# A change to a kernel

A Trainium2 kernel in raw Bass. Each change is traced through the code before it is run; then its result is given, and at the end why.

## The inputs

From the reference program:

~~~python
kernel_name = 'mk_adj_ffn_d1_adj_r2_d8fef7'
_drawn_inputs = setup_inputs
def setup_inputs(seed: int=0):
    np.random.seed(seed)
    _w = jnp.asarray
    def _rec_inputs():
        import jax
        import jax.numpy as jnp
        _gk = jax.random.key(seed)
        x = 7.22e-05 + 1 * jax.random.normal(jax.random.fold_in(_gk, 1), (128, 64, 256), jnp.float32)
        _a = jax.random.bernoulli(jax.random.fold_in(_gk, 2), 0.0625, (128, 64, 64))
        adj = _a.astype(jnp.int32)
        return (x, adj)
    x, adj = _rec_inputs()
    def _L0_gnn_setup():
        import jax, jax.numpy as jnp
        import numpy as np
        ALPHA = 0.2
        MASK_VAL = -1000000000.0
        key = jax.random.key(seed)
        k1, k2, k3, k4 = jax.random.split(key, 4)
        B, N, F_in, F_out = (8, 1024, 256, 256)
        h = jax.random.normal(k1, (B, N, F_in), dtype=jnp.float32)
        adj = jax.random.randint(k2, (B, N, N), 0, 2, dtype=jnp.int32)
        def xavier(k, shape, gain=1.414):
            fan_in, fan_out = (shape[0], shape[1])
            bound = gain * np.sqrt(6.0 / (fan_in + fan_out))
            return jax.random.uniform(k, shape, jnp.float32, -bound, bound)
        W = xavier(k3, (F_in, F_out))
        a = xavier(k4, (2 * F_out, 1))
        return {'h': h, 'adj': adj, 'W': W, 'a': a}
    _L0_gnn_all = _L0_gnn_setup()
    _L0_gnn_in = {k: v for k, v in _L0_gnn_all.items() if k in ('W', 'a')}
    del _L0_gnn_all
    def _L0_ffn_setup():
        import jax, jax.numpy as jnp
        import numpy as np
        B, S, D = (2, 1024, 256)
        E, H, TOP_K = (8, 512, 2)
        SCALE = 1.0
        key = jax.random.key(seed)
        ks = jax.random.split(key, 7)
        s = lambda fan_in: 1.0 / np.sqrt(fan_in)
        return {'x': jax.random.normal(ks[0], (B, S, D), dtype=jnp.float32), 'gate_w': jax.random.normal(ks[1], (E, D), dtype=jnp.float32) * s(D), 'w1': jax.random.normal(ks[2], (E, H, D), dtype=jnp.float32) * s(D), 'w2': jax.random.normal(ks[3], (E, D, H), dtype=jnp.float32) * s(H), 'sg_gate': jax.random.normal(ks[4], (H, D), dtype=jnp.float32) * s(D), 'sg_up': jax.random.normal(ks[5], (H, D), dtype=jnp.float32) * s(D), 'sg_down': jax.random.normal(ks[6], (D, H), dtype=jnp.float32) * s(H)}
    _L0_ffn_all = _L0_ffn_setup()
    _L0_ffn_in = {k: v for k, v in _L0_ffn_all.items() if k in ('gate_w', 'w1', 'w2', 'sg_gate', 'sg_up', 'sg_down')}
    del _L0_ffn_all
    return {'x': x, 'adj': adj, 'L0_gnn_W': _L0_gnn_in['W'], 'L0_gnn_a': _L0_gnn_in['a'], 'L0_ffn_gate_w': _L0_ffn_in['gate_w'], 'L0_ffn_w1': _L0_ffn_in['w1'], 'L0_ffn_w2': _L0_ffn_in['w2'], 'L0_ffn_sg_gate': _L0_ffn_in['sg_gate'], 'L0_ffn_sg_up': _L0_ffn_in['sg_up'], 'L0_ffn_sg_down': _L0_ffn_in['sg_down']}
def setup_inputs(seed=0):
    import zlib
    import numpy as np
    out = dict(_drawn_inputs(seed))
    spreads = {}
    factors = {}
    for name, (base, spread) in spreads.items():
        noise = np.random.default_rng([zlib.crc32(name.encode()), seed]).standard_normal(out[name].shape)
        drawn = base * np.exp(spread * noise) if base else spread * noise
        out[name] = jnp.asarray(drawn.astype(out[name].dtype))
    for name, factor in factors.items():
        out[name] = (out[name] * factor).astype(out[name].dtype)
    return out
~~~

## The kernel

This version passes the check below. Parts that the changes do not touch are left out, as marked.

~~~python
from contextlib import ExitStack
import concourse.bass as bass
from concourse import mybir
ALU = mybir.AluOpType
ACT = mybir.ActivationFunctionType
AX = mybir.AxisListType
F32 = mybir.dt.float32
F32R = mybir.dt.float32r
BF16 = mybir.dt.bfloat16
I32 = mybir.dt.int32
U32 = mybir.dt.uint32
P = 128
# ... lines 13 to 15 left out
def inside(n, count):
    return not isinstance(n, int) or 0 <= n < count
def through(g, par, each):
    return (g + (2 - par)) * each
def hold(eng, sem):
    eng.sem_inc(sem, 1)
class Chain:
    def __init__(self, eng, sem, done):
        self.eng, self.sem, self.value = eng, sem, done
    def step(self, ins):
        ins.then_inc(self.sem, 1)
        self.value = self.value + 1
    def wait(self):
        self.eng.wait_ge(self.sem, self.value)
def wait_if(eng, sem, value):
    if not isinstance(value, int) or value > 0:
        eng.wait_ge(sem, value)
def gat_moe(nc, x, adj, W, a, gate_wT, experts, shared, out):
    T, D = x.shape
    N = adj.shape[1]
    E = gate_wT.shape[2]
    KD = D // P
    GT = 4
    TG = GT * P
    NG = T // TG
    H = 512
    KH = H // P
    WC = KD * H
    REG = T + P
    NB = 2 * T // P + E
    ST_L, ST_OH, ST_POS, ST = 0, GT * E, 3 * GT * E, 3 * GT * E + 2 * GT
# ... lines 47 to 49 left out
    y_dram = nc.dram_tensor("expert_rows", [NB * P, D], F32, kind="Internal").ap()
    with ExitStack() as top:
        def sem(name):
# ... lines 53 to 62 stand in the diff
        part_a(nc, top, sem, locals())
        part_b(nc, top, sem, locals())
        part_c(nc, top, sem, locals())
def part_a(nc, top, sem, v):
    x, adj, W, a, gate_wT = v["x"], v["adj"], v["W"], v["a"], v["gate_wT"]
    T, D, N, E, KD, GT, TG, NG = (v[k] for k in ("T", "D", "N", "E", "KD", "GT", "TG", "NG"))
    REG, NB, WC = v["REG"], v["NB"], v["WC"]
# ... lines 70 to 75 stand in the diff
        def sb(name, shape, dt=F32):
            return ctx.enter_context(nc.sbuf_tensor(name, shape, dt))
# ... lines 78 to 82 left out
        before = sb("before", [P, P], BF16)
# ... lines 84 to 87 left out
        half = sb("half", [P, GT])
# ... lines 89 to 91 left out
        jrow = sb("jrow", [P, NB])
        jrow128 = sb("jrow128", [P, NB])
# ... lines 94 to 97 left out
        gw = sb("gw", [P, KD, E])
        x_sb = sb("x_sb", [P, 2, GT, D])
# ... lines 100 to 103 left out
        mv1 = sb("mv1", [P, 2, GT, 2])
        mv2 = sb("mv2", [P, 2, GT, 2])
        var_eps1 = sb("var_eps1", [P, GT])
        var_eps2 = sb("var_eps2", [P, GT])
        rstd1 = sb("rstd1", [P, 2, GT])
        rstd2 = sb("rstd2", [P, 2, GT])
        shift1 = sb("shift1", [P, 2, GT])
        shift2 = sb("shift2", [P, 2, GT])
        prod1 = sb("prod1", [P, GT])
        prod2 = sb("prod2", [P, GT])
        xn = sb("xn", [P, GT, D])
# ... lines 115 to 131 left out
        xn2 = sb("xn2", [P, 2, GT, D])
        xn2T = sb("xn2T", [P, 2, KD, TG])
# ... lines 134 to 144 left out
        tiles_i = sb("tiles_i", [P, E], I32)
# ... lines 146 to 158 stand in the diff
        ps_P = psum("ps_P", [P, GT, P])
        ps_Z = psum("ps_Z", [P, 2, 2 * D])
        E_SC = ps_P[:].rearrange("p t i -> p (t i)")[:, 0:GT * N]
        E_L, E_R, E_TOT = (ps_E[:, n * GT * E:(n + 1) * GT * E] for n in range(3))
        E_TOT = E_TOT[:, 0:E]
        names = ("a_const a_const2 a_wload a_wext mv1_ready ln1_ready xn_ready xnT_ready xnT_copied wh_ready "
# ... lines 165 to 171 stand in the diff
            S[n] = [sem(n + "_even"), sem(n + "_odd")]
        x_g = x.rearrange("(g t p) d -> p g t d", p=P, t=GT)
        adj_g = adj.rearrange("(g t p) j -> p g t j", p=P, t=GT)
        x2_g = x2_dram.rearrange("(g t p) d -> p g t d", p=P, t=GT)
# ... lines 176 to 188 stand in the diff
            sp.dma_start(w_ext[:, :, 0:D], W.rearrange("(k p) f -> p k f", p=P)).then_inc(S["a_wload"], 16)
            sp.dma_start(a_rows[:], a.rearrange("(o s f) u -> o s (f u)", o=1, s=2).to_broadcast([P, 2, D])).then_inc(S["a_wload"], 16)
            for g in range(2):
                sp.dma_start(x_sb[:, g], one(x_g, g)).then_inc(S["a_xin"][g], 32)
            sp.dma_start(gw[:], gate_wT).then_inc(S["a_wload"], 16)
            for g in range(2):
                sp.dma_start(adj_sb[:, g], one(adj_g, g)).then_inc(S["a_adjin"][g], 32)
                sp.dma_start(x_again[:, g], one(x_g, g)).then_inc(S["a_again"][g], 32)
            def body(i, par):
                if inside(i + 4, NG):
                    sp.wait_ge(S["xn_ready"], i + 3)
                    sp.dma_start(x_sb[:, par], one(x_g, i + 4)).then_inc(S["a_xin"][par], 32)
                if inside(i + 3, NG) and inside(i + 1, NG):
                    sp.wait_ge(S["centred_ready"], i + 2)
                    sp.dma_start(adj_sb[:, 1 - par], one(adj_g, i + 3)).then_inc(S["a_adjin"][1 - par], 32)
                if inside(i - 1, NG):
                    sp.wait_ge(S["xn2T_copied"], i)
                    sp.dma_start(one(xT_dram, i - 1), xn2T[:, 1 - par]).then_inc(S["xT_stored"][1 - par], 32)
                if inside(i, NG):
                    sp.wait_ge(S["mv2_ready"], i + 1)
# ... lines 209 to 215 stand in the diff
        @block.gpsimd
        def _(pool):
            ch = Chain(pool, S["c_psetup"], 0)
# ... lines 219 to 243 left out
            def layer_norm(g, par, mv, var_eps, rstd, prod, shift, c, ready, used, mv_ready):
                ch = Chain(pool, S[c], g * 3)
                pool.wait_ge(S[mv_ready], g + 1)
                wait_if(pool, S[used], g - 1)
                hold(pool, S["pool_held"])
                ch.step(pool.tensor_scalar(var_eps[:], mv[:, par, :, 1], EPS, None, ALU.add))
                ch.wait()
                ch.step(pool.tensor_tensor(rstd[:, par], var_eps[:], half[:], ALU.pow))
                ch.wait()
                ch.step(pool.tensor_tensor(prod[:], mv[:, par, :, 0], rstd[:, par], ALU.mult))
                ch.wait()
# ... lines 255 to 262 stand in the diff
                    for s in range(2):
                        for t in range(GT):
                            c = s * GT + t
                            pool.indirect_dma_start(
                                out=regions, out_offset=bass.IndirectOffsetOnAxis(ap=scatter_row[:, par, c:c + 1], axis=0),
# ... lines 268 to 273 stand in the diff
                pool.indirect_dma_start(
                    out=regions, out_offset=bass.IndirectOffsetOnAxis(ap=pad_row[:, e:e + 1], axis=0),
                    in_=zero_rows[:], in_offset=None).then_inc(S["padded"], 16)
# ... lines 277 to 280 left out
        def _(act):
            def normed(g, par, dst, src, rstd, shift, ln_ready, ready):
                act.wait_ge(S[ln_ready], g + 1)
                for t in range(GT):
                    last = act.activation(dst[:, t], src[:, par, t], ACT.Identity,
                                          bias=shift[:, par, t:t + 1], scale=rstd[:, par, t:t + 1])
                last.then_inc(S[ready], 1)
            def body(i, par):
                X, Y, V, Q = i + 2, i + 1, i, i - 1
                hasX, hasY, hasV, hasQ = (inside(g, NG) for g in (X, Y, V, Q))
                if hasQ:
# ... lines 292 to 305 stand in the diff
                    wait_if(act, S["xT_stored"][1 - par], through(Q - 2, 1 - par, 16))
                    for k in range(KD):
                        last = act.copy(xn2T[:, 1 - par, k], ps_T[:, k])
# ... lines 309 to 322 left out
                if hasY:
                    act.wait_ge(S["probsT_ready"], Y + 1)
# ... lines 325 to 332 stand in the diff
            pe.wait_ge(S["a_wext"], 1)
# ... lines 334 to 354 stand in the diff
                    pe.matmul(E_SC, same_graph[:], ej_diag[:].rearrange("p t j -> p (t j)"),
                              start=True, stop=True).then_inc(S["score_ready"], 1)
                if hasV:
                    pe.wait_ge(S["probsT_copied"], V + 1)
                    for t in range(GT):
                        if t % 2 == 0:
                            wait_if(pe, S["relu_ready"], (V - 1) * 2 + (t // 2 + 1))
                        last = pe.matmul(ps_Z[:, t // 2, (t % 2) * D:(t % 2 + 1) * D], probsT[:, t], wh[:, par, t, 0:D],
# ... lines 363 to 375 stand in the diff
                    for t in range(1, GT):
                        pe.matmul(E_R[:, t * E:], ones_b[:], chosen[:, 0:(GT - t) * E], start=False, stop=(t == GT - 1))
# ... lines 378 to 383 stand in the diff
                        wait_if(pe, S["wh_copied"], X * GT + (t - 1))
                        for k in range(KD):
                            last = pe.matmul(ps_W[:, t % 2, 0:WX], xnT[:, k, t * P:(t + 1) * P], w_ext[:, k],
# ... lines 387 to 395 left out
        def _(dve):
# ... lines 397 to 414 left out
            ch.wait()
            dve.memset(wa_tmp[:, 0:1], 0.0).then_inc(S["a_wext"], 1)
            def spread(ap, n):
                return ap.unsqueeze(2).to_broadcast([P, GT, n])
            def stats(g, par):
                ch = Chain(dve, S["c_stats1"], g * GT)
                dve.wait_ge(S["a_xin"][par], through(g, par, 16))
                for t in range(GT):
                    ch.step(dve.bn_stats(stats1[:, t], x_sb[:, par, t]))
                ch.wait()
                wait_if(dve, S["ln1_ready"], g - 1)
                hold(dve, S["dve_held"])
                for t in range(GT):
                    last = dve.bn_aggr(mv1[:, par, t], stats1[:, t])
                last.then_inc(S["mv1_ready"], 1)
# ... lines 430 to 505 left out
            def place(g, par):
                ch = Chain(dve, S["c_pos"], g * 5)
                dve.wait_ge(S["c_rank"], (g + 1) * 8)
                dve.wait_ge(S["prefix_ready"], g + 1)
                ch.step(dve.tensor_tensor(pos_e[:].rearrange("p (t e) -> p t e", t=GT), E_R.rearrange("p (t e) -> p t e", t=GT),
                                          free_row[:].unsqueeze(1).to_broadcast([P, GT, E]), ALU.add))
                ch.wait()
                ch.step(dve.tensor_tensor(free_row[:], free_row[:], E_TOT, ALU.add))
                ch.step(dve.tensor_tensor(pos_tmp[:], stash[:, ST_OH:ST_POS].rearrange("p (s c) -> p s c", s=2),
                                          pos_e[:].unsqueeze(1).to_broadcast([P, 2, GT * E]), ALU.mult))
                ch.wait()
                ch.step(dve.tensor_reduce(stash[:, ST_POS:ST], pos_tmp[:].rearrange("p s (t e) -> p (s t) e", e=E), AX.X, ALU.add))
                ch.wait()
                wait_if(dve, S["scattered"][par], through(g - 2, par, 16 * 2 * GT))
                dve.tensor_copy(scatter_row[:, par], stash[:, ST_POS:ST]).then_inc(S["rows_ready"], 1)
                if isinstance(g, int):
                    dst = stash_all[:, g]
                else:
                    dst = stash_all[:, bass.ds(g, 1)].rearrange("p o c -> p (o c)")
# ... lines 525 to 542 stand in the diff
                    softmax_out(Y)
            rounds(dve, body)
            ch = Chain(dve, S["c_mid"], 0)
            def do(ins):
                ch.step(ins)
                ch.wait()
            do(dve.tensor_tensor(count[:], free_row[:], exp_base[:], ALU.subtract))
            do(dve.tensor_scalar(pad_f[:], free_row[:], lane[:, 0:1], None, ALU.add))
            dve.tensor_copy(pad_row[:], pad_f[:]).then_inc(S["pad_ready"], 1)
# ... lines 552 to 558 left out
            end_tile = sums[:, 3]
            do(dve.tensor_tensor(first_tile[:], end_tile, tiles[:], ALU.subtract))
            do(dve.scalar_tensor_tensor(out=offset[:], in0=first_tile[:], scalar=-float(P), in1=exp_base[:], op0=ALU.mult, op1=ALU.add))
            b = [t[:].rearrange("p (j e) -> p j e", e=E) for t in big]
            def by_e(ap):
# ... lines 564 to 609 stand in the diff
        xT_hi = sb("xT_hi", [P, 2, KD, P], F32R)
        xT_lo = sb("xT_lo", [P, 2, KD, P], F32R)
        hid = sb("hid", [P, 2, H])
# ... lines 613 to 624 stand in the diff
        block = ctx.enter_context(nc.Block())
        EARLY = 8
        def steps(eng, body, by_weights=False):
# ... lines 628 to 644 left out
        def _(sp):
# ... lines 646 to 648 left out
            def body(j, slot):
# ... lines 650 to 653 left out
                if inside(j - 2, NB):
                    sp.wait_ge(S["y_copied"], j - 1)
                    row = (j - 2) * P
                    dst = y_dram[row:row + P] if isinstance(j, int) else y_dram[bass.ds(row, P)]
# ... lines 658 to 676 stand in the diff
                if e + 2 < E:
                    pool.wait_ge(S["w_split"], e + 1)
                    pool.dma_start(w_raw[:, e % 2], experts[:, e + 2]).then_inc(S["w_loaded"][e % 2], 16)
        @block.scalar
        def _(act):
            def body(j, slot):
# ... lines 683 to 686 left out
                if inside(j + 1, NB):
                    act.wait_ge(S["xT_ready"], j + 2)
                    act.copy(xT_hi[:, 1 - par].rearrange("p k t -> p (k t)"), ps_X[:, 0:D]).then_inc(S["xhi_ready"], 1)
                if inside(j - 1, NB):
# ... lines 691 to 697 stand in the diff
        def _(dve):
            def body(j, slot):
# ... lines 700 to 709 left out
                if inside(j - 2, NB):
                    dve.wait_ge(S["y_ready"], j - 1)
                    wait_if(dve, S["y_stored"][par], through(j - 4, par, 16))
                    dve.tensor_copy(y_sb[:, par], ps_Y[:, par, 0:D]).then_inc(S["y_copied"], 1)
# ... lines 714 to 719 stand in the diff
            def start(slot):
                return pe.snap(start_of[slot % 4], min_val=0, max_val=(E - 1) * 2 * WC)
            def body(j, slot, waiting=False):
# ... lines 723 to 728 left out
                    pe.wait_ge(S["w_split"], pe.value_load(tile_num[0:1, bass.ds(j, 1)], min_val=1, max_val=E))
# ... lines 730 to 748 left out
                if inside(j - 2, NB):
# ... lines 750 to 752 left out
                    for k in range(KH):
                        for lhs, rhs in ((hT_hi, w_hi), (hT_lo, w_hi), (hT_hi, w_lo)):
                            last = pe.matmul(ps_Y[:, par, 0:D], lhs[:, par, k], rhs[:, bass.ds(base2 + (WC + k * D), D)],
# ... lines 756 to 758 left out
                if inside(j + 1, NB):
                    pe.reg_load(start_of[(slot + 1) % 4], tile_exp[0:1, bass.ds(j + 1, 1)])
# ... lines 761 to 772 stand in the diff
        xT = sb("xT", [P, 2, KD, TG])
        xT_h = sb("xT_h", [P, 2, KD, TG], F32R)
        xT_l = sb("xT_l", [P, 2, KD, TG], F32R)
        x2_in = sb("x2_in", [P, 2, GT, D])
        gate = sb("gate", [P, 2, TG])
        hidT = sb("hidT", [P, 2, TG])
        hidT_h = sb("hidT_h", [P, 2, KH, TG], F32R)
        hidT_l = sb("hidT_l", [P, 2, KH, TG], F32R)
# ... lines 781 to 783 left out
        out_sb = sb("out_sb", [P, 2, GT, D])
        ps_G = psum("ps_G", [P, 2, TG])
# ... lines 786 to 792 stand in the diff
        x2_g = x2_dram.rearrange("(g t p) d -> p g t d", p=P, t=GT)
# ... lines 794 to 797 left out
        def rounds(eng, body):
            for g in range(4):
                body(g, g % 2)
            with eng.Fori(0, (NG - 6) // 2) as n:
                for u in range(2):
                    body(n * 2 + (4 + u), u)
            for g in range(NG - 2, NG + 1):
                body(g, g % 2)
# ... lines 806 to 827 left out
        def _(pool):
            def body(g, par):
                if inside(g, NG):
# ... lines 831 to 833 left out
                    for s in range(2):
                        for t in range(GT):
                            c = s * GT + t
                            pool.indirect_dma_start(
                                out=y_in[:, par, s, t], out_offset=None, in_=y_dram,
                                in_offset=bass.IndirectOffsetOnAxis(ap=rows_l[:, par, c:c + 1], axis=0)).then_inc(S["gathered"][par], 32)
# ... lines 840 to 845 stand in the diff
                act.wait_ge(S["xT_loaded"][par], through(g, par, 16))
                wait_if(act, S["up_ready"], (g - 1) * KH)
                act.copy(xT_h[:, par], xT[:, par]).then_inc(S["xhi_ready"], 1)
            split(0, 0)
            def body(g, par):
                if not inside(g, NG):
                    return
                for b in range(KH):
# ... lines 854 to 860 left out
                    if b == 1 and inside(g + 1, NG):
                        split(g + 1, 1 - par)
# ... lines 863 to 868 stand in the diff
            def split(g, par):
                dve.wait_ge(S["xhi_ready"], g + 1)
                wait_if(dve, S["up_ready"], (g - 1) * KH)
                dve.tensor_tensor(xT_l[:, par], xT[:, par], xT_h[:, par].bitcast(F32), ALU.subtract).then_inc(S["xlo_ready"], 1)
            split(0, 0)
            def tables(g, par):
                wait_if(dve, S["gathered"][par], through(g - 2, par, 16 * 2 * GT))
                wait_if(dve, S["out_ready"], (g - 1) * GT)
# ... lines 877 to 899 stand in the diff
                if inside(g, NG):
                    tables(g, par)
                    for b in range(KH):
                        dve.wait_ge(S["silu_ready"], g * KH + (b + 1))
                        dve.wait_ge(S["up_ready"], g * KH + (b + 1))
                        dve.tensor_tensor(hidT[:, b % 2], ps_U[:, b % 2], gate[:, b % 2], ALU.mult).then_inc(S["hid_ready"], 1)
                        dve.wait_ge(S["hhi_ready"], g * KH + (b + 1))
                        dve.tensor_tensor(hidT_l[:, par, b], hidT[:, b % 2], hidT_h[:, par, b].bitcast(F32),
# ... lines 908 to 915 stand in the diff
            pe.wait_ge(S["s_split"], 1)
            def up_product(dst, m, par, b):
                n = 0
# ... lines 919 to 950 stand in the diff
    import concourse.bacc as bacc
# ... lines 952 to 955 left out
    B, N, D = x.shape
    E, H, _ = arr("L0_ffn_w1").shape
    P_, KD, KH = 128, D // 128, H // 128
# ... lines 959 to 979 left out
~~~

## The check

Each version is built for the chip and then run in the instruction-level simulator with its race detector on. The run must end, and the outputs must be finite and agree with the reference within bounds. A version can fail by a data race, a semaphore race, a deadlock, NaN or inf, wrong values, a read of memory that it has not written, or a refusal by the build. The simulator fills memory that was never written with NaN and refuses most reads of bytes that still belong to an earlier tile.

## Change 1, to the kernel above

~~~diff
--- before.py
+++ after.py
@@ -53,10 +53,14 @@
             return top.enter_context(nc.semaphore(name))
         def keep(name, shape, dt=F32):
             return top.enter_context(nc.sbuf_tensor(name, shape, dt))
+        w_raw = keep("w_raw", [P, 2, 2 * WC])
+        w_first = (sem("w_first_even"), sem("w_first_odd"))
         ident = keep("ident", [P, P])
         stash_all = keep("stash_all", [P, NG, ST])
         tile_row = keep("tile_row", [P, NB], I32)
         tile_exp = keep("tile_exp", [P, NB], I32)
+        offset = keep("offset", [P, E])
+        gap = keep("gap", [P, NG, GT])
         tile_num = keep("tile_num", [P, NB], I32)
         row_of = keep("row_of", [P, NG, 2 * GT], U32)
         weight_of = keep("weight_of", [P, NG, 2 * GT])
@@ -70,6 +74,7 @@
     ST_L, ST_OH, ST_POS, ST = v["ST_L"], v["ST_OH"], v["ST_POS"], v["ST"]
     ident, stash_all, tile_row, tile_exp = v["ident"], v["stash_all"], v["tile_row"], v["tile_exp"]
     tile_num, row_of, weight_of = v["tile_num"], v["row_of"], v["weight_of"]
+    w_raw, w_first, experts, offset = v["w_raw"], v["w_first"], v["experts"], v["offset"]
     regions, x2_dram, xT_dram = v["regions"], v["x2_dram"], v["xT_dram"]
     WX = D + 2
     with ExitStack() as ctx:
@@ -146,13 +151,11 @@
         tiles = sb("tiles", [P, E])
         sums = sb("sums", [P, 4, E])
         first_tile = sb("first_tile", [P, E])
-        offset = sb("offset", [P, E])
+        offset_step = sb("offset_step", [P, E])
         pad_f = sb("pad_f", [P, E])
         pad_row = sb("pad_row", [P, E], U32)
-        big = [sb(f"big{i}", [P, NB * E]) for i in range(3)]
+        big = [sb(f"big{i}", [P, NB * E]) for i in range(2)]
         tab = sb("tab", [P, 4, NB])
-        v_top = sb("v_top", [P, NG, 2, GT])
-        small = sb("small", [P, 3, NG * GT])
         ps_T = psum("ps_T", [P, KD, TG])
         ps_W = psum("ps_W", [P, 2, 512])
         ps_E = psum("ps_E", [P, 512])
@@ -165,7 +168,7 @@
                  "wh_copied diag_ready score_ready score_read centred_ready exp_ready probs_ready probsT_ready "
                  "probsT_copied z_ready expz_ready relu_ready x2_ready mv2_ready ln2_ready "
                  "xn2_ready xn2T_ready xn2T_copied logits_ready chosen_ready prefix_ready "
-                 "rows_ready pad_ready padded gap_ready gapexp_ready "
+                 "rows_ready pad_ready padded "
                  "c_stats1 c_softmax c_probs c_elu c_rank c_pos c_mid c_ln1 c_ln2 c_setup c_psetup dve_held pool_held")
         S = {n: sem(n) for n in names.split()}
         for n in "a_xin a_again a_adjin x2_stored xT_stored scattered".split():
@@ -176,13 +179,13 @@
         def one(ap, g):
             return ap[:, g] if isinstance(g, int) else ap[:, bass.ds(g, 1)].rearrange("p o t d -> p (o t) d")
         block = ctx.enter_context(nc.Block())
-        def rounds(eng, body, ahead=2):
-            for i in range(-2, 4):
+        def rounds(eng, body):
+            for i in range(-3, 4):
                 body(i, i % 2)
-            with eng.Fori(0, (NG - 4 - ahead) // 2) as n:
+            with eng.Fori(0, (NG - 8) // 2) as n:
                 for u in range(2):
                     body(n * 2 + (4 + u), u)
-            for i in range(NG - ahead, NG + 2):
+            for i in range(NG - 4, NG + 2):
                 body(i, i % 2)
         @block.sync
         def _(sp):
@@ -209,7 +212,9 @@
                     sp.dma_start(one(x2_g, i), x2[:, par]).then_inc(S["x2_stored"][par], 32)
                 if inside(i + 2, NG) and inside(i, NG):
                     sp.dma_start(x_again[:, par], one(x_g, i + 2)).then_inc(S["a_again"][par], 32)
-            rounds(sp, body, 4)
+            rounds(sp, body)
+            for e in range(2):
+                sp.dma_start(w_raw[:, e], experts[:, e]).then_inc(w_first[e], 16)
             for par in range(2):
                 sp.wait_ge(S["x2_stored"][par], through(NG - 2 + par, par, 16))
                 sp.wait_ge(S["xT_stored"][par], through(NG - 2 + par, par, 16))
@@ -255,8 +260,6 @@
                 hold(pool, S["pool_held"])
                 pool.tensor_scalar(shift[:, par], prod[:], -1.0, None, ALU.mult).then_inc(S[ready], 1)
             def body(i, par):
-                if inside(i + 2, NG):
-                    layer_norm(i + 2, par, mv1, var_eps1, rstd1, prod1, shift1, "c_ln1", "ln1_ready", "xn_ready", "mv1_ready")
                 if inside(i - 2, NG):
                     pool.wait_ge(S["rows_ready"], i - 1)
                     hold(pool, S["pool_held"])
@@ -268,6 +271,8 @@
                                 in_=xn2[:, par, t, :], in_offset=None).then_inc(S["scattered"][par], 32)
                 if inside(i, NG):
                     layer_norm(i, par, mv2, var_eps2, rstd2, prod2, shift2, "c_ln2", "ln2_ready", "xn2_ready", "mv2_ready")
+                if inside(i + 3, NG):
+                    layer_norm(i + 3, 1 - par, mv1, var_eps1, rstd1, prod1, shift1, "c_ln1", "ln1_ready", "xn_ready", "mv1_ready")
             rounds(pool, body)
             pool.wait_ge(S["pad_ready"], 1)
             for e in range(E):
@@ -292,14 +297,14 @@
                     wait_if(act, S["xn2T_ready"], Q - 1)
                     wait_if(act, S["scattered"][1 - par], through(Q - 2, 1 - par, 16 * 2 * GT))
                     normed(Q, 1 - par, xn2[:, 1 - par], x2, rstd2, shift2, "ln2_ready", "xn2_ready")
-                if hasX:
-                    wait_if(act, S["xnT_ready"], X)
-                    normed(X, par, xn, x_sb, rstd1, shift1, "ln1_ready", "xn_ready")
                 if hasV:
                     for h in range(2):
                         act.wait_ge(S["z_ready"], V * 2 + (h + 1))
                         wait_if(act, S["x2_ready"], (V - 1) * 2 + (h + 1))
                         act.activation(exp_z[:, h], ps_Z[:, h], ACT.Exp).then_inc(S["expz_ready"], 1)
+                if hasX:
+                    wait_if(act, S["xnT_ready"], X)
+                    normed(X, par, xn, x_sb, rstd1, shift1, "ln1_ready", "xn_ready")
                 if hasQ:
                     act.wait_ge(S["xn2T_ready"], Q + 1)
                     wait_if(act, S["logits_ready"], Q - 1)
@@ -325,8 +330,6 @@
                     wait_if(act, S["z_ready"], Y * 2)
                     act.copy(probsT[:], ps_P[:]).then_inc(S["probsT_copied"], 1)
             rounds(act, body)
-            act.wait_ge(S["gap_ready"], 1)
-            act.activation(small[:, 1], small[:, 0], ACT.Exp).then_inc(S["gapexp_ready"], 1)
         @block.tensor
         def _(pe):
             pe.wait_ge(S["a_const"], 1)
@@ -334,21 +337,6 @@
             def body(i, par):
                 X, Y, V, Q, Z = i + 2, i + 1, i, i - 1, i - 2
                 hasX, hasY, hasV, hasQ, hasZ = (inside(g, NG) for g in (X, Y, V, Q, Z))
-                if hasZ:
-                    pe.wait_ge(S["xn2T_copied"], Z + 1)
-                    wait_if(pe, S["rows_ready"], Z)
-                    for t in range(GT):
-                        for k in range(KD):
-                            last = pe.matmul(E_L[:, t * E:(t + 1) * E], xn2T[:, par, k, t * P:(t + 1) * P], gw[:, k],
-                                             start=(k == 0), stop=(k == KD - 1))
-                    last.then_inc(S["logits_ready"], 1)
-                if hasQ:
-                    pe.wait_ge(S["xn2_ready"], Q + 1)
-                    pe.wait_ge(S["xnT_copied"], min(Q + 3, NG) if isinstance(Q, int) else Q + 3)
-                    for k in range(KD):
-                        for t in range(GT):
-                            last = pe.transpose(ps_T[:, k, t * P:(t + 1) * P], xn2[:, 1 - par, t, k * P:(k + 1) * P], ident[:])
-                    last.then_inc(S["xn2T_ready"], 1)
                 if hasY:
                     pe.wait_ge(S["diag_ready"], Y + 1)
                     wait_if(pe, S["probsT_copied"], Y)
@@ -363,13 +351,13 @@
                                          start=True, stop=True)
                         if t % 2 == 1:
                             last.then_inc(S["z_ready"], 1)
-                if hasX:
-                    pe.wait_ge(S["xn_ready"], X + 1)
-                    wait_if(pe, S["xn2T_copied"], X - 2)
+                if hasQ:
+                    pe.wait_ge(S["xn2_ready"], Q + 1)
+                    pe.wait_ge(S["xnT_copied"], min(Q + 3, NG) if isinstance(Q, int) else Q + 3)
                     for k in range(KD):
                         for t in range(GT):
-                            last = pe.transpose(ps_T[:, k, t * P:(t + 1) * P], xn[:, t, k * P:(k + 1) * P], ident[:])
-                    last.then_inc(S["xnT_ready"], 1)
+                            last = pe.transpose(ps_T[:, k, t * P:(t + 1) * P], xn2[:, 1 - par, t, k * P:(k + 1) * P], ident[:])
+                    last.then_inc(S["xn2T_ready"], 1)
                 if hasZ:
                     pe.wait_ge(S["chosen_ready"], Z + 1)
                     pe.matmul(E_R, before[:], chosen[:], start=True, stop=False)
@@ -378,6 +366,21 @@
                     for t in range(GT):
                         last = pe.matmul(E_TOT, ones_b[:], chosen[:, t * E:(t + 1) * E], start=(t == 0), stop=(t == GT - 1))
                     last.then_inc(S["prefix_ready"], 1)
+                if hasX:
+                    pe.wait_ge(S["xn_ready"], X + 1)
+                    wait_if(pe, S["xn2T_copied"], X - 2)
+                    for k in range(KD):
+                        for t in range(GT):
+                            last = pe.transpose(ps_T[:, k, t * P:(t + 1) * P], xn[:, t, k * P:(k + 1) * P], ident[:])
+                    last.then_inc(S["xnT_ready"], 1)
+                if hasQ:
+                    pe.wait_ge(S["xn2T_copied"], Q + 1)
+                    wait_if(pe, S["rows_ready"], Q)
+                    for t in range(GT):
+                        for k in range(KD):
+                            last = pe.matmul(E_L[:, t * E:(t + 1) * E], xn2T[:, 1 - par, k, t * P:(t + 1) * P], gw[:, k],
+                                             start=(k == 0), stop=(k == KD - 1))
+                    last.then_inc(S["logits_ready"], 1)
                 if hasX:
                     pe.wait_ge(S["xnT_copied"], X + 1)
                     for t in range(GT):
@@ -525,18 +528,17 @@
                 ch.step(dve.tensor_copy(dst, stash[:]))
                 ch.wait()
             def body(i, par):
-                X, Y, V, Z = i + 2, i + 1, i, i - 2
-                hasX, hasY, hasV, hasZ = (inside(g, NG) for g in (X, Y, V, Z))
+                U, Y, V, Z = i + 3, i + 1, i, i - 2
+                hasU, hasY, hasV, hasZ = (inside(g, NG) for g in (U, Y, V, Z))
                 if hasY:
                     diag(Y, 1 - par)
-                if hasX:
-                    stats(X, par)
+                if hasU:
+                    stats(U, 1 - par)
                 if hasZ:
                     choose(Z)
+                    place(Z, par)
                 if hasY:
                     softmax_in(Y, 1 - par)
-                if hasZ:
-                    place(Z, par)
                 if hasV:
                     elu_add(V, par)
                 if hasY:
@@ -564,46 +566,29 @@
                 return ap.unsqueeze(1).to_broadcast([P, NB, E])
             def by_j(ap):
                 return ap.unsqueeze(2).to_broadcast([P, NB, E])
+            do(dve.tensor_copy(offset_step[:, 0:1], offset[:, 0:1]))
+            do(dve.tensor_tensor(offset_step[:, 1:E], offset[:, 1:E], offset[:, 0:E - 1], ALU.subtract))
             do(dve.tensor_tensor(b[0], by_j(jrow[:]), by_e(first_tile[:]), ALU.is_ge))
-            do(dve.tensor_tensor(b[1], by_j(jrow[:]), by_e(end_tile), ALU.is_ge))
-            do(dve.tensor_tensor(b[0], b[0], b[1], ALU.subtract))
-            do(dve.tensor_tensor(b[2], by_j(jrow128[:]), by_e(offset[:]), ALU.add))
-            do(dve.tensor_tensor(b[2], b[2], b[0], ALU.mult))
-            do(dve.tensor_reduce(tab[:, 0], b[2], AX.X, ALU.add))
-            do(dve.tensor_reduce(tab[:, 1], b[1], AX.X, ALU.add))
-            do(dve.tensor_scalar(tab[:, 2], b[1][:, :, E - 1], float((E - 1) * REG), None, ALU.mult))
-            do(dve.tensor_tensor(tile_row[:], tab[:, 0], tab[:, 2], ALU.add))
-            do(dve.tensor_scalar(tile_exp[:], tab[:, 1], float(E - 1), float(2 * WC), ALU.min, ALU.mult))
-            do(dve.tensor_scalar(tile_num[:], tab[:, 1], 1.0, float(E), ALU.add, ALU.min))
-            oh = stash_all[:, :, ST_OH:ST_POS].rearrange("p g (c e) -> p g c e", e=E)
-            flat = big[0][:, 0:NG * 2 * GT * E]
-            do(dve.tensor_tensor(flat.rearrange("p (g c e) -> p g c e", e=E, g=NG), oh,
-                                 offset[:].unsqueeze(1).unsqueeze(1).to_broadcast([P, NG, 2 * GT, E]), ALU.mult))
-            do(dve.tensor_reduce(big[1][:, 0:NG * 2 * GT], flat.rearrange("p (q e) -> p q e", e=E), AX.X, ALU.add))
-            do(dve.tensor_tensor(row_of[:], stash_all[:, :, ST_POS:ST],
-                                 big[1][:, 0:NG * 2 * GT].rearrange("p (g c) -> p g c", g=NG), ALU.subtract))
-            for s in range(2):
-                do(dve.tensor_tensor(flat[:, 0:NG * GT * E].rearrange("p (g c) -> p g c", g=NG),
-                                     stash_all[:, :, ST_OH + s * GT * E:ST_OH + (s + 1) * GT * E],
-                                     stash_all[:, :, ST_L:ST_L + GT * E], ALU.mult))
-                do(dve.tensor_reduce(v_top[:, :, s], flat[:, 0:NG * GT * E].rearrange("p (g t e) -> p g t e", g=NG, e=E), AX.X, ALU.add))
-            sm = small[:].rearrange("p s (g t) -> p s g t", g=NG)
-            dve.tensor_tensor(sm[:, 0], v_top[:, :, 1], v_top[:, :, 0], ALU.subtract).then_inc(S["gap_ready"], 1)
-            dve.wait_ge(S["gapexp_ready"], 1)
-            do(dve.tensor_scalar(small[:, 2], small[:, 1], 1.0, None, ALU.add))
-            do(dve.reciprocal(small[:, 0], small[:, 2]))
-            do(dve.tensor_copy(weight_of[:, :, 0:GT], sm[:, 0]))
-            do(dve.tensor_tensor(weight_of[:, :, GT:2 * GT], sm[:, 1], sm[:, 0], ALU.mult))
+            ch.step(dve.tensor_reduce(tab[:, 1], b[0], AX.X, ALU.add))
+            do(dve.tensor_tensor(b[1], b[0], by_e(offset_step[:]), ALU.mult))
+            do(dve.tensor_reduce(tab[:, 0], b[1], AX.X, ALU.add))
+            do(dve.tensor_tensor(tab[:, 0], tab[:, 0], jrow128[:], ALU.add))
+            do(dve.tensor_scalar(tab[:, 2], jrow[:], end_tile[:, E - 1:E], None, ALU.is_lt))
+            do(dve.scalar_tensor_tensor(out=tab[:, 3], in0=tab[:, 0], scalar=-float((E - 1) * REG), in1=tab[:, 2], op0=ALU.add, op1=ALU.mult))
+            do(dve.tensor_scalar(tile_row[:], tab[:, 3], float((E - 1) * REG), None, ALU.add))
+            do(dve.tensor_scalar(tile_exp[:], tab[:, 1], -1.0, float(2 * WC), ALU.add, ALU.mult))
+            do(dve.tensor_copy(tile_num[:], tab[:, 1]))
 def part_b(nc, top, sem, v):
     experts, E, D, KD, H, KH, WC, NB = (v[k] for k in ("experts", "E", "D", "KD", "H", "KH", "WC", "NB"))
     ident, tile_row, tile_exp, tile_num, regions, y_dram = (v[k] for k in ("ident", "tile_row", "tile_exp", "tile_num", "regions", "y_dram"))
-    REG = v["REG"]
+    REG, NG, GT, stash_all, offset = (v[k] for k in ("REG", "NG", "GT", "stash_all", "offset"))
+    ST_L, ST_OH, ST_POS, ST = (v[k] for k in ("ST_L", "ST_OH", "ST_POS", "ST"))
+    w_raw, w_first, row_of, gap = (v[k] for k in ("w_raw", "w_first", "row_of", "gap"))
     with ExitStack() as ctx:
         def sb(name, shape, dt=F32):
             return ctx.enter_context(nc.sbuf_tensor(name, shape, dt))
         def psum(name, shape):
             return ctx.enter_context(nc.psum_tensor(name, shape, F32))
-        w_raw = sb("w_raw", [P, 2, 2 * WC])
         w_hi = sb("w_hi", [P, E * 2 * WC], F32R)
         w_lo = sb("w_lo", [P, E * 2 * WC], F32R)
         rows = sb("rows", [P, 2, D])
@@ -613,12 +598,15 @@
         hT_hi = sb("hT_hi", [P, 2, KH, P], F32R)
         hT_lo = sb("hT_lo", [P, 2, KH, P], F32R)
         y_sb = sb("y_sb", [P, 2, D])
+        picked = sb("picked", [P, NG * 2 * GT * E])
+        picked_sum = sb("picked_sum", [P, NG, 2 * GT])
+        v_top = sb("v_top", [P, NG, 2, GT])
         ps_X = psum("ps_X", [P, 512])
         ps_H = psum("ps_H", [P, 2, H])
         ps_HT = psum("ps_HT", [P, 2, KH, P])
         ps_Y = psum("ps_Y", [P, 2, 512])
-        names = ("w_first_loaded w_first_hi w_first_split w_split_hi w_split xT_ready xhi_ready xlo_ready h_ready silu_ready hT_ready "
-                 "hhi_ready hlo_ready y_ready y_copied")
+        names = ("w_first_hi w_first_split w_split_hi w_split xT_ready xhi_ready xlo_ready h_ready silu_ready hT_ready "
+                 "hhi_ready hlo_ready y_ready y_copied tables")
         S = {n: sem("b_" + n) for n in names.split()}
         for n in "w_loaded rows_loaded y_stored".split():
             S[n] = [sem(f"b_{n}_even"), sem(f"b_{n}_odd")]
@@ -658,19 +646,19 @@
                     sp.dma_start(dst, y_sb[:, par]).then_inc(S["y_stored"][par], 32)
             load(0, 0)
             load(1, 1)
-            sp.dma_start(w_raw[:, 0], experts[:, 0]).then_inc(S["w_first_loaded"], 16)
             steps(sp, body)
             for par in range(2):
                 sp.wait_ge(S["y_stored"][par], through(NB - 2 + par, par, 16))
         @block.gpsimd
         def _(pool):
-            pool.dma_start(w_raw[:, 1], experts[:, 1]).then_inc(S["w_loaded"][1], 16)
+            pool.wait_ge(w_first[1], 16)
             pool.wait_ge(S["w_first_split"], 1)
             pool.dma_start(w_raw[:, 0], experts[:, 2]).then_inc(S["w_loaded"][0], 16)
             pool.sem_inc(S["w_split"], 1)
             for e in range(1, E):
                 c = slice(e * 2 * WC, (e + 1) * 2 * WC)
-                pool.wait_ge(S["w_loaded"][e % 2], 16 * ((e + 1) // 2))
+                if e >= 2:
+                    pool.wait_ge(S["w_loaded"][e % 2], 16 * (e // 2))
                 pool.tensor_copy(w_hi[:, c], w_raw[:, e % 2]).then_inc(S["w_split_hi"], 1)
                 pool.wait_ge(S["w_split_hi"], e)
                 pool.tensor_tensor(w_lo[:, c], w_raw[:, e % 2], w_hi[:, c].bitcast(F32), ALU.subtract).then_inc(S["w_split"], 1)
@@ -691,7 +679,7 @@
                     act.wait_ge(S["hT_ready"], j)
                     wait_if(act, S["y_ready"], j - 2)
                     act.copy(hT_hi[:, 1 - par], ps_HT[:, 1 - par]).then_inc(S["hhi_ready"], 1)
-            act.wait_ge(S["w_first_loaded"], 16)
+            act.wait_ge(w_first[0], 16)
             act.copy(w_hi[:, 0:2 * WC], w_raw[:, 0]).then_inc(S["w_first_hi"], 1)
             steps(act, body)
         @block.vector
@@ -714,6 +702,22 @@
             dve.wait_ge(S["w_first_hi"], 1)
             dve.tensor_tensor(w_lo[:, 0:2 * WC], w_raw[:, 0], w_hi[:, 0:2 * WC].bitcast(F32), ALU.subtract).then_inc(S["w_first_split"], 1)
             steps(dve, body)
+            ch = Chain(dve, S["tables"], 0)
+            def do(ins):
+                ch.step(ins)
+                ch.wait()
+            oh = stash_all[:, :, ST_OH:ST_POS].rearrange("p g (c e) -> p g c e", e=E)
+            do(dve.tensor_tensor(picked[:].rearrange("p (g c e) -> p g c e", e=E, g=NG), oh,
+                                 offset[:].unsqueeze(1).unsqueeze(1).to_broadcast([P, NG, 2 * GT, E]), ALU.mult))
+            do(dve.tensor_reduce(picked_sum[:], picked[:].rearrange("p (g c e) -> p g c e", e=E, g=NG), AX.X, ALU.add))
+            do(dve.tensor_tensor(row_of[:], stash_all[:, :, ST_POS:ST], picked_sum[:], ALU.subtract))
+            half = picked[:, 0:NG * GT * E]
+            for s in range(2):
+                do(dve.tensor_tensor(half.rearrange("p (g c) -> p g c", g=NG),
+                                     stash_all[:, :, ST_OH + s * GT * E:ST_OH + (s + 1) * GT * E],
+                                     stash_all[:, :, ST_L:ST_L + GT * E], ALU.mult))
+                do(dve.tensor_reduce(v_top[:, :, s], half.rearrange("p (g t e) -> p g t e", g=NG, e=E), AX.X, ALU.add))
+            do(dve.tensor_tensor(gap[:], v_top[:, :, 1], v_top[:, :, 0], ALU.subtract))
         @block.tensor
         def _(pe):
             start_of = [pe.alloc_register(f"weights_{n}") for n in range(4)]
@@ -761,12 +765,16 @@
             steps(pe, body, True)
 def part_c(nc, top, sem, v):
     shared, D, KD, H, KH, WC, NG, GT, TG = (v[k] for k in ("shared", "D", "KD", "H", "KH", "WC", "NG", "GT", "TG"))
+    gap = v["gap"]
     row_of, weight_of, y_dram, x2_dram, xT_dram, out = (v[k] for k in ("row_of", "weight_of", "y_dram", "x2_dram", "xT_dram", "out"))
     with ExitStack() as ctx:
         def sb(name, shape, dt=F32):
             return ctx.enter_context(nc.sbuf_tensor(name, shape, dt))
         def psum(name, shape):
             return ctx.enter_context(nc.psum_tensor(name, shape, F32))
+        gap_exp = sb("gap_exp", [P, NG, GT])
+        gap_sum = sb("gap_sum", [P, NG, GT])
+        gap_inv = sb("gap_inv", [P, NG, GT])
         s_raw = sb("s_raw", [P, 3 * WC])
         s_hi = sb("s_hi", [P, 3, WC], F32R)
         s_lo = sb("s_lo", [P, 3, WC], F32R)
@@ -786,7 +794,7 @@
         ps_U = psum("ps_U", [P, 2, TG])
         ps_D = psum("ps_D", [P, 2, 2, D])
         names = ("s_loaded s_hi_ready s_split xhi_ready xlo_ready gate_ready up_ready silu_ready "
-                 "hid_ready hhi_ready hlo_ready down_ready idx_ready first_ready out_ready c_comb held")
+                 "hid_ready hhi_ready hlo_ready down_ready idx_ready first_ready out_ready c_comb held gap_exp_ready weights")
         S = {n: sem("c_" + n) for n in names.split()}
         for n in "xT_loaded x2_loaded gathered stored".split():
             S[n] = [sem(f"c_{n}_even"), sem(f"c_{n}_odd")]
@@ -840,6 +848,7 @@
             rounds(pool, body)
         @block.scalar
         def _(act):
+            act.activation(gap_exp[:], gap[:], ACT.Exp).then_inc(S["gap_exp_ready"], 1)
             act.wait_ge(S["s_loaded"], 16)
             act.copy(s_hi[:].rearrange("p m c -> p (m c)"), s_raw[:]).then_inc(S["s_hi_ready"], 1)
             def split(g, par):
@@ -863,6 +872,15 @@
             rounds(act, body)
         @block.vector
         def _(dve):
+            ch = Chain(dve, S["weights"], 0)
+            dve.wait_ge(S["gap_exp_ready"], 1)
+            ch.step(dve.tensor_scalar(gap_sum[:], gap_exp[:], 1.0, None, ALU.add))
+            ch.wait()
+            ch.step(dve.reciprocal(gap_inv[:], gap_sum[:]))
+            ch.wait()
+            ch.step(dve.tensor_copy(weight_of[:, :, 0:GT], gap_inv[:]))
+            ch.step(dve.tensor_tensor(weight_of[:, :, GT:2 * GT], gap_exp[:], gap_inv[:], ALU.mult))
+            ch.wait()
             dve.wait_ge(S["s_hi_ready"], 1)
             dve.tensor_tensor(s_lo[:].rearrange("p m c -> p (m c)"), s_raw[:], s_hi[:].rearrange("p m c -> p (m c)").bitcast(F32),
                               ALU.subtract).then_inc(S["s_split"], 1)
@@ -877,23 +895,23 @@
                 r, w = (t[:, g] if isinstance(g, int) else t[:, bass.ds(g, 1)].rearrange("p o c -> p (o c)") for t in (row_of, weight_of))
                 dve.tensor_copy(rows_l[:, par], r)
                 dve.tensor_copy(weights_l[:, par], w).then_inc(S["idx_ready"], 1)
-            def combine(g, par):
-                ch = Chain(dve, S["c_comb"], g * GT)
-                dve.wait_ge(S["x2_loaded"][par], through(g, par, 16))
-                wait_if(dve, S["stored"][par], through(g - 2, par, 16))
-                dve.wait_ge(S["gathered"][par], through(g, par, 16 * 2 * GT))
-                dve.wait_ge(S["idx_ready"], g + 1)
-                for h in range(2):
-                    ts = slice(2 * h, 2 * h + 2)
-                    dve.wait_ge(S["down_ready"], g * 2 + (h + 1))
-                    dve.scalar_tensor_tensor(out=out_sb[:, par, ts], in0=ps_D[:, h], scalar=-1.0, in1=x2_in[:, par, ts],
-                                             op0=ALU.add, op1=ALU.add).then_inc(S["first_ready"], 1)
-                dve.wait_ge(S["first_ready"], g * 2 + 2)
-                for t in range(GT):
+            def combine(g, par, h):
+                ch = Chain(dve, S["c_comb"], g * GT + h * 2)
+                if h == 0:
+                    dve.wait_ge(S["x2_loaded"][par], through(g, par, 16))
+                    wait_if(dve, S["stored"][par], through(g - 2, par, 16))
+                    dve.wait_ge(S["gathered"][par], through(g, par, 16 * 2 * GT))
+                    dve.wait_ge(S["idx_ready"], g + 1)
+                ts = slice(2 * h, 2 * h + 2)
+                dve.wait_ge(S["down_ready"], g * 2 + (h + 1))
+                dve.scalar_tensor_tensor(out=out_sb[:, par, ts], in0=ps_D[:, h], scalar=-1.0, in1=x2_in[:, par, ts],
+                                         op0=ALU.add, op1=ALU.add).then_inc(S["first_ready"], 1)
+                dve.wait_ge(S["first_ready"], g * 2 + (h + 1))
+                for t in range(2 * h, 2 * h + 2):
                     ch.step(dve.scalar_tensor_tensor(out=out_sb[:, par, t], in0=y_in[:, par, 0, t], scalar=weights_l[:, par, t:t + 1],
                                                      in1=out_sb[:, par, t], op0=ALU.mult, op1=ALU.add))
                 ch.wait()
-                for t in range(GT):
+                for t in range(2 * h, 2 * h + 2):
                     dve.scalar_tensor_tensor(out=out_sb[:, par, t], in0=y_in[:, par, 1, t], scalar=weights_l[:, par, GT + t:GT + t + 1],
                                              in1=out_sb[:, par, t], op0=ALU.mult, op1=ALU.add).then_inc(S["out_ready"], 1)
             def body(g, par):
@@ -908,8 +926,12 @@
                                           ALU.subtract).then_inc(S["hlo_ready"], 1)
                         if b == 1 and inside(g + 1, NG):
                             split(g + 1, 1 - par)
+                        if b == 1 and inside(g - 1, NG):
+                            combine(g - 1, 1 - par, 0)
+                elif inside(g - 1, NG):
+                    combine(g - 1, 1 - par, 0)
                 if inside(g - 1, NG):
-                    combine(g - 1, 1 - par)
+                    combine(g - 1, 1 - par, 1)
             rounds(dve, body)
         @block.tensor
         def _(pe):
@@ -919,32 +941,33 @@
                 for k in range(KD):
                     col = slice(k * H + b * P, k * H + (b + 1) * P)
                     for lhs, rhs in ((s_hi, xT_h), (s_lo, xT_h), (s_hi, xT_l)):
-                        last = nc.tensor.matmul(dst, lhs[:, m, col], rhs[:, par, k], start=(n == 0), stop=(n == 3 * KD - 1))
+                        last = pe.matmul(dst, lhs[:, m, col], rhs[:, par, k], start=(n == 0), stop=(n == 3 * KD - 1))
                         n += 1
                 return last
+            def down(G, par, h):
+                if h == 0:
+                    pe.wait_ge(S["hlo_ready"], (G + 1) * KH)
+                wait_if(pe, S["first_ready"], (G - 1) * 2 + (h + 1))
+                for t in range(2):
+                    n = 0
+                    for k in range(KH):
+                        col = slice((2 * h + t) * P, (2 * h + t + 1) * P)
+                        for lhs, rhs in ((hidT_h, s_hi), (hidT_l, s_hi), (hidT_h, s_lo)):
+                            last = pe.matmul(ps_D[:, h, t], lhs[:, par, k, col], rhs[:, 2, k * D:(k + 1) * D],
+                                             start=(n == 0), stop=(n == 3 * KH - 1))
+                            n += 1
+                last.then_inc(S["down_ready"], 1)
             def body(g, par):
                 if inside(g, NG):
                     pe.wait_ge(S["xlo_ready"], g + 1)
-                    for b in range(KH):
+                for b in range(KH):
+                    if inside(g, NG):
                         wait_if(pe, S["silu_ready"], g * KH + (b - 1))
                         up_product(ps_G[:, b % 2], 0, par, b).then_inc(S["gate_ready"], 1)
                         wait_if(pe, S["hid_ready"], g * KH + (b - 1))
                         up_product(ps_U[:, b % 2], 1, par, b).then_inc(S["up_ready"], 1)
-                if inside(g - 1, NG):
-                    G = g - 1
-                    pe.wait_ge(S["hlo_ready"], g * KH)
-                    for t in range(GT):
-                        if t % 2 == 0:
-                            wait_if(pe, S["first_ready"], (G - 1) * 2 + (t // 2 + 1))
-                        n = 0
-                        for k in range(KH):
-                            col = slice(t * P, (t + 1) * P)
-                            for lhs, rhs in ((hidT_h, s_hi), (hidT_l, s_hi), (hidT_h, s_lo)):
-                                last = pe.matmul(ps_D[:, t // 2, t % 2], lhs[:, 1 - par, k, col], rhs[:, 2, k * D:(k + 1) * D],
-                                                 start=(n == 0), stop=(n == 3 * KH - 1))
-                                n += 1
-                        if t % 2 == 1:
-                            last.then_inc(S["down_ready"], 1)
+                    if b % 2 == 1 and inside(g - 1, NG):
+                        down(g - 1, 1 - par, b // 2)
             rounds(pe, body)
 def kernel(**inputs):
     import numpy as np
~~~

### Trace

1. The diff in order, with T = 8192, D = 256, NG = 16, E = 8, NB = 136, WC = 1024.
   - Top: `w_raw` (16 KiB per partition), `offset` and `gap` become kept; `w_first` is a new semaphore pair.
   - Part a: `big` has two buffers, `offset_step` is new, `v_top` and `small` leave, and the gap semaphores leave.
   - `rounds`: starts at -3 for every engine, with Fori over (NG - 8)//2 = 4 trips and a tail from NG - 4.
   - SP: the `ahead` argument goes; two loads of `w_raw` are appended.
   - Pool and DVE: the first layer norm's statistics move to group i + 3, parity `1 - par`.
   - ACT: the exp of `ps_Z` now precedes the normalisation of X.
   - PE: the order of blocks changes; logits move from Z to Q.
   - `c_mid`: new formulas for `tile_row`, `tile_exp`, `tile_num`.
   - Part b: expert waits change; row and gap tables are made after `steps`.
   - Part c: weights from `gap`; `combine` and the down product are split in halves.

2. The `rounds` ranges. The integer trips are -3..3, the Fori gives i = n*2 + 4 + u for n = 0..3, so 4..11, and the tail is 12..17. All trips occur once. Inside the Fori the largest reached group is i + 4 = 15, which SP uses, and i + 3 = 14. Parity agrees, since -3 % 2 = 1 in Python. Range ends are sound. The new trip i = -3 must be run on every engine.

3. Trip i = -3 on DVE, Pool, ACT and PE. DVE has U = 0, so `stats(U, 1 - par)` is `stats(0, 0)`; Y = -2, V = -3 and Z = -5 are all outside. Pool runs `layer_norm(0, 0, ...)`. ACT has X = -1 and PE has X = -1, so both are empty there. Over all trips U covers 0..15 (i = -3..12), each once, with parity U % 2. These engines take the extra trip as intended.

4. Trip i = -3 on SP. The unchanged body reads `if inside(i + 4, NG):`, then `sp.wait_ge(S["xn_ready"], i + 3)` and `sp.dma_start(x_sb[:, par], one(x_g, i + 4)).then_inc(S["a_xin"][par], 32)`. With i = -3, i + 4 = 1 is inside, the wait is for 0 and holds nothing, par = 1. So SP loads group 1 into `x_sb[:, 1]`. Does something already load it? The prologue has `for g in range(2): sp.dma_start(x_sb[:, g], one(x_g, g)).then_inc(S["a_xin"][g], 32)`. Group 1 is thus loaded twice. Before, the first trip was -2, whose i + 4 = 2 was the first group not preloaded. The other branches at -3 are skipped: i + 1 = -2, i - 1 = -4 and i = -3 are outside.

5. Is the second load ordered behind the first? Between them SP issues only `gw`, `adj_sb` and `x_again` loads, with no wait on `a_xin[1]`. The Trainium skill's DMA page says that two DMAs through the same queue are not ordered, and that only the full completion semaphore orders them. Both write `x_sb[:, 1]`, all 4 KiB per partition. That is a write against a write with nothing between, certain on every schedule.

6. Consequences for the readers. `stats(1, 1)` waits for `through(1, 1, 16)` = (1 + 2 - 1)*16 = 32. The two loads bring `a_xin[1]` to 64, so 32 can be met while the other load is still writing the tile that `bn_stats` reads. Group 3 is loaded at SP trip i = -1 after `xn_ready` >= 2, bringing the count to 96. `stats(3, 1)` waits for (3 + 2 - 1)*16 = 64, already met by the duplicate. DVE runs it at trip 0 and may read group 1's rows while group 3 is landing. Its other waits in front, `ln1_ready` >= 2 included, concern groups 0 and 1 and not this load. The count stays 32 ahead for every odd group, so the load wait no longer orders any of them. Values could also be wrong, but the overlapping access comes earlier.

7. Could the same wait count as a semaphore race? The waits for 32 on `a_xin[1]` can be met by increments of either in-flight load. That is a second fault from the same line; the colliding writes precede the wait that reads them.

8. Part a's remaining order. SP trip i - 1 loads group i + 3 after `xn_ready` >= i + 2; ACT gives that in trip i - 1 and needs Pool's layer norm of trip i - 2, so no ring forms. The logits of Q in trip i wait for `rows_ready` >= Q, which DVE gives at `place(Z)` in the same trip; DVE's `choose(Z)` needs the logits of trip i - 1, and `prefix_ready` is issued by PE ahead of the logits. `xn2T[:, 1 - par]` matches Q's parity. `rows_ready` also closes E_R and E_TOT reads before a new write to that bank.

9. `w_raw` and the expert waits. The loads have `w_first[0]` and `w_first[1]`, 16 each; ACT waits for the first, Pool for the second. Later `w_loaded[0]` counts experts 2, 4, 6 as 16, 32, 48 against 16*(e//2): e = 2 gives 16, e = 4 gives 32. Odd: experts 3, 5, 7 give 16, 32, 48 and waits are 16, 32, 48. The overwrite of slot 0 follows `w_first_split`. Closed by these counts.

10. Tile tables. The count of `first_tile` <= j, with first_tile[0] = 0, is at least 1, so `tile_num` is that count and `tile_exp` is (count - 1)*2*WC. The telescoping `offset_step` sum gives offset of the last opened expert. Tiles past the end become (E - 1)*REG. `tab[:, 1]` is stepped without a wait, but the next `do` waits on both. The tables agree with the old ones, apart from `tile_exp` and `tile_num` past the last tile, where the old clamps give expert 7 as well.

11. Part c. `gap` is written in part b by DVE with a wait, read by ACT in the next block. `combine(g - 1, ..., 0)` sits at b = 1, after PE's `down(..., 0)` in the same b; PE at b = 2 waits `silu_ready` and `hid_ready` for b = 1 only, both given before `combine`. `first_ready` counts two per group in order. No ring. `picked` is 4 KiB, a small growth.

12. Weighing: the repeated group 1 load in step 4 is met almost at the start and on every schedule; the spoiled `a_xin[1]` count follows from it, and nothing else examined breaks. The forecast is a data race on `x_sb[:, 1]`, with a semaphore race on `a_xin[1]` as the nearest rival.

Verdict before the run: it fails with a data race (chance of passing: 4 in 100).

### Result

The version failed with a data race.

~~~text
RaceCondition: Single-core race (core 0)
WRITE(x_sb) without proper synchronization with prior op WRITE(x_sb) that updates a_xin_odd to 32, but this WRITE only waited on a_xin_odd >= 0. Both are SDMA packets (numbered per (queue, engine) ring, over the whole run, in the order their producers registered them): prior is packets on HWDGE queue of SP (qSPDynamicHW) engines 0,1,2,3,4,5,6,7,8,9,10,11,12,13,14,15 (#3 on engine 0); current is packets on HWDGE queue of SP (qSPDynamicHW) engines 0,1,2,3,4,5,6,7,8,9,10,11,12,13,14,15 (#9 on engine 0): same ring (engine 0), but no packet from #3 up to (not including) #9 carries DMB or WB, and a  [cut]
Prior Instruction I-55 :  SP DMACopy out=[dt.float32@x_sb_set+1024:[[2048, 128], [256, 4], [1, 256]]] in=[dt.float32@in_x_set+131072:[[256, 128], [32768, 4], [1, 256]]] queue=qSPDynamicHW mode=Copy oob_is_err=True cce_op=AluOpType.bypass single_packet=False ant_dge_precooked=True  update:S[a_xin_odd]+=32
Current Instruction I-62 :  SP DMACopy wait:S[xn_ready]>=0 out=[dt.float32@x_sb_set+1024:[[2048, 128], [256, 4], [1, 256]]] in=[dt.float32@in_x_set+131072:[[256, 128], [32768, 4], [1, 256]]] queue=qSPDynamicHW mode=Copy oob_is_err=True cce_op=AluOpType.bypass single_packet=False ant_dge_precooked=True  update:S[a_xin_odd]+=32
~~~

## Trying a fix

Step 4 found this fault and step 5 the missing order: I-55 is the preload of group 1 into `x_sb[:, 1]`, I-62 the load of trip -3, whose wait on `xn_ready` for 0 holds nothing. The message is cut. SP must skip this load at trip -3 only.

~~~diff
--- before.py
+++ after.py
@@ -199,5 +199,5 @@
                 sp.dma_start(x_again[:, g], one(x_g, g)).then_inc(S["a_again"][g], 32)
             def body(i, par):
-                if inside(i + 4, NG):
+                if inside(i + 4, NG) and inside(i + 2, NG):
                     sp.wait_ge(S["xn_ready"], i + 3)
                     sp.dma_start(x_sb[:, par], one(x_g, i + 4)).then_inc(S["a_xin"][par], 32)
~~~

At trip -3, `inside(i + 2, NG)` sees -1 and skips the load. From trip -2 to 11 both tests hold, so groups 2 to 15 are loaded once, and `a_xin` odd counts 32, 64 and on, as `through` expects. SP's other branches are empty at -3. The guard adds no count or space. What remains is a fault hidden until now in the reordered blocks, the expert loads or the halved `combine`; their printed waits appear to close. Chance of passing: 85 in 100.

The patched version failed with a data race.

~~~text
RaceCondition: Single-core race (core 0)
WRITE(stats1) without proper synchronization with prior op READ(stats1) which is DVE instruction #22, but this WRITE is only synchronized with DVE instructions through #21.
Prior Instruction I-2020 : DVE BNStatsAggregate out=[dt.float32@mv1_set:[[16, 128], [1, 2]]] in=[dt.float32@stats1_set:[[24, 128], [1, 6]]] 
Current Instruction I-2025 : DVE BNStats wait:S[a_xin_odd]>=32 out=[dt.float32@stats1_set:[[24, 128], [1, 6]]] in=[dt.float32@x_sb_set+1024:[[2048, 128], [1, 256]]]  update:S[c_stats1]++1
~~~

### A second try, on top of the first

The run shows the first fault gone; another that it hid now shows. I-2020 is group 0's first `bn_aggr`, reading `stats1[:, 0]`; I-2025 is group 1's first `bn_stats`, overwriting those bytes, with a wait only on `a_xin_odd`. `c_stats1` counts the `bn_stats` steps, so `ch.wait()` stands before the aggregates and covers none of them. The change moved `stats` to U = i + 3: `stats(0)` and `stats(1)` now run in trips -3 and -2, where `diag`, `choose`, `softmax_in` and `elu_add` are all outside. Before, `diag(0)` stood between them, and its waits likely followed from `mv1_ready`. `stats(2)` follows only `diag(0)`, so it may miss group 1's aggregates too. Every `stats(g)` has to wait for `mv1_ready` >= g, given by the last aggregate of group g - 1; inside `stats` one line serves all groups.

~~~diff
--- before.py
+++ after.py
@@ -422,4 +422,5 @@
             def stats(g, par):
                 ch = Chain(dve, S["c_stats1"], g * GT)
+                wait_if(dve, S["mv1_ready"], g)
                 dve.wait_ge(S["a_xin"][par], through(g, par, 16))
                 for t in range(GT):
~~~

After group g - 1, `mv1_ready` stands at g, raised by DVE's last `bn_aggr`, which completes after the other three. The wait thus closes the reuse of `stats1` for every group, and group 0 skips it. It looks back to DVE's own issued work, so no ring forms; the next increment comes after it, so Pool's waits keep their counts. The risk left is another reuse that the old block order covered, in left-out lines or the later parts. Chance of passing: 77 in 100.

The patched version passed the check.

The run confirms both lines together on this check; it was not run on a chip. The patch cures both faults and gives up no part of the change. "Every `stats(g)` has to wait" is too strong: from `stats(6)` on, `place` in the trip before already waits for DVE instructions behind the previous aggregates, so the wait is redundant there. That `diag(0)` gave the old order rests on left-out lines.

## Why change 1 failed

The Trainium skill's DMA page gives the first rule: a write after an earlier write on the same ring needs a completion wait. Before the change SP's trips began at -2, so the body's first load was group 2, which the prologue had not loaded.

The second rule is for one engine's own buffer: a write over bytes that an earlier DVE instruction reads needs a wait or an explicit drain that covers that reader. Waits on the producing steps alone do not. Between the first two calls of `stats` the old trips had `diag(0)`, whose left-out lines likely held such a wait. The first patch alone failed on this reuse.

On a chip the pair writes equal bytes, but the extra 32 on `a_xin` lets `stats(3, 1)` pass its wait of 64 before group 3 has landed. Harm is possible; not run.

The trace in hindsight. The forecast of a data race on `x_sb[:, 1]` was right. Step 4 decided it, with step 5 supplying the missing order.

False words: step 6, "Its other waits in front, `ln1_ready` >= 2 included": that wait stands behind the four `bn_stats`. Step 10, "apart from `tile_exp` and `tile_num` past the last tile": there is no exception, as old and new both give expert 7 and number 8. Step 11, "for b = 1 only": at b = 2 the waits are for g*KH + 1, block 0's.

Step 3's "as intended" and step 12's "nothing else examined breaks" overlooked the reuse of `stats1`, which failed once the first fault was gone. Step 8 rests on the left-out `choose`.

The spoiled `a_xin[1]` count of steps 6 and 7 is gone in the patched version, since the duplicate load is. No run tested it separately.

To carry over. When a software-pipelined loop gains an earlier first trip, evaluate each engine's guards at that trip against what the prologue already loaded, and recheck the waits that protect buffers of any stage moved ahead.
